# A change to a kernel

A Trainium2 kernel in raw Bass. Each change is traced through the code before it is run; then its result is given, and at the end why.

## The inputs

From the reference program:

~~~python
kernel_name = 'mk_macaron_d1_jaxref_r4_9a4957'
~~~

The reference program's inputs, by name, type and shape:

~~~text
L0_attn_x: float32 [4, 1024, 256]
L0_attn_ln_w: float32 [256]
L0_attn_ln_b: float32 [256]
L0_attn_W_in: float32 [256, 1120]
L0_attn_conv_w: float32 [4, 1, 544]
L0_attn_conv_b: float32 [544]
L0_attn_A_log: float32 [64]
L0_attn_Dp: float32 [64]
L0_attn_dt_bias: float32 [64]
L0_attn_rms_w: float32 [512]
L0_attn_W_out: float32 [512, 256]
L0_ffn_router_w: float32 [8, 256]
L0_ffn_w1: float32 [8, 256, 512]
L0_ffn_w2: float32 [8, 512, 256]
~~~

## The kernel

This version passes the check below. Parts that the changes do not touch are left out, as marked.

~~~python
import math
from contextlib import ExitStack
import concourse.bass as bass
from concourse import mybir
F32, F16 = mybir.dt.float32, mybir.dt.float16
U32, I32 = mybir.dt.uint32, mybir.dt.int32
ALU = mybir.AluOpType
ACT = mybir.ActivationFunctionType
AX = mybir.AxisListType
ds = bass.ds
P = 128
B, T, D = 4, 1024, 256
E, HID = 8, 512
QT = P // B
NT = B * T // P
KD, KH = D // P, HID // P
CAP = B * T + P
NS = 2 * NT + E
WSCALE = 64.0
EPS = 1e-5
DI, DS_, DC, NH = 512, 16, 4, 64
HP = DI // NH
NB = DI // P
C_ID, C_INC, C_GT, C_BLK, C_HALF, C_QM, C_BM, C_IOTA, C_ECAP, C_TRI, C_TAB = range(11)
STAGE = 2
ARENA = 8 * 1024
CLAMP = -110.0
DOWN = 2.0 ** -20
A_LOG_MAX = 88.0
C_W = [P, P, P, B * DS_, P, QT, B, E, E, 1, NS]
C_OFF = [sum(C_W[:i]) for i in range(len(C_W) + 1)]
V_LNW, V_LNB, V_CW, V_CB, V_RMS, V_DTB, V_DP, V_AL = range(8)
V_W = [KD, KD, (NB + 1) * DC, NB + 1, NB, NH, NH, NH]
V_OFF = [sum(V_W[:i]) for i in range(len(V_W) + 1)]
RUN = dict.fromkeys(("var", "rstd", "count_ps", "pad", "table", "slots"), 1)
# ... lines 36 to 40 left out
TABLE_STEPS = 43
class Chain:
    def __init__(self, eng, sem, per_tile, before=0):
        self.eng, self.sem, self.per, self.before = eng, sem, per_tile, before
    def at(self, tile):
        self.base, self.n = tile * self.per + self.before * self.per, 0
    def link(self, ins):
        self.n += 1
        ins.then_inc(self.sem, 1)
        self.eng.wait_ge(self.sem, self.base + self.n)
    def done(self):
        assert self.n == self.per, (self.n, self.per)
def build(nc, a, out):
    with ExitStack() as ctx:
        def sb(name, shape, dt=F32):
            return ctx.enter_context(nc.sbuf_tensor(name, shape, dt))
        def sem(name):
            return ctx.enter_context(nc.semaphore(name))
        banks = [ctx.enter_context(nc.psum_tensor(f"bank{i}", [P, 512], F32)) for i in range(8)]
        X = sb("X", [P, NT * D])
# ... lines 61 to 65 left out
        def const(i, n=None):
            return cst[:, C_OFF[i]:C_OFF[i] + (n or C_W[i])]
# ... lines 68 to 73 left out
        disp = nc.dram_tensor("disp", (E * CAP, 2 * D), F16, kind="Internal").ap()
        yrows = nc.dram_tensor("yrows", (NS * P, D), F32, kind="Internal").ap()
        arena = sb("arena", [P, ARENA])
        used = [0]
        def carve(cols, dt=F32, rows=P):
            n = cols * (1 if dt != F16 else 0) or cols // 2
            at, used[0] = used[0], used[0] + n
            assert used[0] <= ARENA, used[0]
            v = arena[0:rows, at:at + n]
            return v if dt == F32 else v.bitcast(dt)
# ... lines 84 to 133 left out
        R = [carve(NH * QT) for p in range(2)]
# ... lines 135 to 139 left out
        wo = sb("wo", [P, NB * D])
# ... lines 141 to 145 left out
        U = [sb(f"U{p}", [P, (NB + 1) * B * (QT + DC - 1)]) for p in range(2)]
        cv = sb("cv", [P, (NB + 1) * P])
        th = sb("th", [P, (NB + 1) * P])
# ... lines 149 to 163 left out
        y1 = sb("y1", [P, DI])
        y2 = sb("y2", [P, DI])
        tz = sb("tz", [P, DI])
        gz = [sb(f"gz{p}", [P, DI]) for p in range(2)]
        G = sb("G", [P, DI])
        GT = carve(DI)
# ... lines 170 to 172 left out
        mss = sb("mss", [P, 3])
        s = {}
        def S(name):
            if name not in s:
                s[name] = sem(name)
            return s[name]
        def hold(eng, name):
            eng.sem_inc(S(f"held_{name}"), 1)
        def Xk(k):
            return X[:, ds(k * D, D)] if not isinstance(k, int) else X[:, k * D:(k + 1) * D]
        def row(t, k, n):
            return t[:, ds(k * n, n)]
        xv = a["x"].rearrange("b (k t) d -> k b t d", t=QT)
        ov = out.rearrange("b (k t) d -> k b t d", t=QT)
        NCHUNK = E * KD * HID // 2048
# ... lines 188 to 205 left out
        def split_weights(dve, act):
            n = 0
            for w in (w1, w2):
                for c in range(NCHUNK):
                    hi, lo = (w[h][:, c * 2048:(c + 1) * 2048] for h in "hl")
                    if act:
                        act.wait_ge(S(f"stage_in{n % 2}"), 32 * (n // 2 + 1))
                        act.activation(hi, stage[n % 2][:, :], ACT.Copy, scale=WSCALE).then_inc(S("high_done"), 1)
                    else:
                        dve.wait_ge(S("high_done"), n + 1)
# ... lines 216 to 231 left out
        def pool_rstd(pool, r):
            if r == 0:
                pool.memset(mhalf[:, :], -0.5).then_inc(S("mhalf_set"), 1)
                pool.memset(zrow[:, :], 0.0).then_inc(S("zrow_set"), 1)
            pool.wait_ge(S("mhalf_set"), 1)
            pool.wait_ge(S("var"), 1 + r * RUN["var"])
            pool.tensor_tensor(rstd[:, :], var[:, :], mhalf[:, :], ALU.pow).then_inc(S("rstd"), 1)
# ... lines 239 to 322 left out
        def route_act(act, r):
            if r == 0:
                act.sem_inc(S("drow_free"), 2)
            with act.Fori(0, NT // 2) as i:
                for p in range(2):
                    k = i * 2 + p
                    act.wait_ge(S("xh"), k + 1 + r * RUN["xh"])
                    act.wait_ge(S("drow_free"), k + 1 + r * RUN["drow_free"])
                    act.activation(drow[p][:, 0:D], xh[p][:, :], ACT.Copy).then_inc(S("hi"), 1)
                    act.wait_ge(S("xt_ps"), k + 1 + r * RUN["xt_ps"])
                    act.activation(xT[p][:, :], banks[p][:, 0:D], ACT.Copy).then_inc(S("xt"), 1)
                    act.wait_ge(S("lo"), k + 1 + r * RUN["lo"])
                    act.wait_ge(S("hi"), k + 1 + r * RUN["hi"])
# ... lines 336 to 382 left out
        def experts_sync(sp, r):
            sp.wait_ge(S("padded"), 16 * E + r * RUN["padded"])
            sp.wait_ge(S("table"), 1 + r * RUN["table"])
            if r == 0:
                sp.sem_inc(S("xin_free"), 2)
            with sp.Fori(0, NS // 2) as i:
                for p in range(2):
                    t = i * 2 + p
                    at = sp.value_load(tabi[0:1, ds(t + NS, 1)], min_val=0, max_val=E * CAP - P)
                    sp.wait_ge(S("xin_free"), t + 1 + r * RUN["xin_free"])
                    sp.dma_start(xin[p][:, :], disp[ds(at, P), :]).then_inc(S(f"xin_{p}"), 16)
        def experts_store(pool, r):
            with pool.Fori(0, NS // 2) as i:
                for p in range(2):
                    t = i * 2 + p
                    pool.wait_ge(S("ysb"), t + 1 + r * RUN["ysb"])
                    pool.dma_start(yrows[ds(t * P, P), :], ysb[p][:, :]).then_inc(S(f"yst_{p}"), 16)
        def experts_pe(pe, r):
            pe.wait_ge(S("table"), 1 + r * RUN["table"])
            def turn(i, p, t):
                pe.wait_ge(S(f"xin_{p}"), i * 16 + 16 + r * RUN["xin"])
                pe.wait_ge(S("xth_free"), t + 1 + r * RUN["xth_free"])
                for c in range(4):
                    m = pe.transpose(banks[p].bitcast(F16)[:, c * P:(c + 1) * P], xin[p][:, c * P:(c + 1) * P], ident16)
                m.then_inc(S("turned"), 1)
            def up(p, t):
                e = pe.value_load(tabi[0:1, ds(t, 1)], min_val=0, max_val=E - 1)
                pe.wait_ge(S("xth"), t + 1 + r * RUN["xth"])
                pe.wait_ge(S("h_free"), t + 1 + r * RUN["h_free"])
                for m in range(KH):
                    o = banks[2 + p][:, m * P:(m + 1) * P]
                    for c in range(KD):
                        hi, lo = xTh[p][:, c * P:(c + 1) * P], xTh[p][:, (KD + c) * P:(KD + c + 1) * P]
                        for n, (w, x) in enumerate((("h", hi), ("h", lo), ("l", hi))):
                            mm = pe.matmul(o, w1[w][:, ds(e * (KD * HID) + (c * HID + m * P), P)], x,
                                           start=c == 0 and n == 0, stop=c == KD - 1 and n == 2)
                mm.then_inc(S("up"), 1)
            def down(p, t):
                e = pe.value_load(tabi[0:1, ds(t, 1)], min_val=0, max_val=E - 1)
                pe.wait_ge(S("hl"), t + 1 + r * RUN["hl"])
                pe.wait_ge(S("y_free"), t + 1 + r * RUN["y_free"])
                o = banks[4 + p][:, 0:D]
                for c in range(KH):
                    hi, lo = hh[p][:, c * P:(c + 1) * P], hl[p][:, c * P:(c + 1) * P]
                    for n, (x, w) in enumerate(((hi, "h"), (hi, "l"), (lo, "h"))):
                        mm = pe.matmul(o, x, w2[w][:, ds(e * (KH * D) + c * D, D)],
                                       start=c == 0 and n == 0, stop=c == KH - 1 and n == 2)
                mm.then_inc(S("down"), 1)
# ... lines 431 to 445 left out
        def experts_act(act, r):
            def relu(p, t):
                act.wait_ge(S("up"), t + 1 + r * RUN["up"])
                act.wait_ge(S("hl_free"), t + 1 + r * RUN["hl_free"])
                act.activation(hr[p][:, :], banks[2 + p][:, :], ACT.Relu, scale=1.0 / WSCALE).then_inc(S("hr"), 1)
                act.wait_ge(S("hr"), t + 1 + r * RUN["hr"])
                act.sem_inc(S("h_free"), 1)
                act.wait_ge(S("hh_free"), t + 1 + r * RUN["hh_free"])
                act.activation(hh[p][:, :], hr[p][:, :], ACT.Square).then_inc(S("hh"), 1)
            def yout(p, t, i):
                act.wait_ge(S("down"), t + 1 + r * RUN["down"])
                act.sem_inc(S("hh_free"), 1)
                if not isinstance(i, int) or i:
                    act.wait_ge(S(f"yst_{p}"), i * 16 + r * RUN["yst"])
                act.activation(ysb[p][:, :], banks[4 + p][:, 0:D], ACT.Copy).then_inc(S("ysb"), 1)
                act.wait_ge(S("ysb"), t + 1 + r * RUN["ysb"])
                act.sem_inc(S("y_free"), 1)
# ... lines 463 to 466 left out
            def pair(i):
                relu(1, i * 2 + 1)
                yout(0, i * 2, i)
                relu(0, i * 2 + 2)
                yout(1, i * 2 + 1, i)
# ... lines 472 to 479 left out
            def take(p, t):
                dve.wait_ge(S("turned"), t + 1 + r * RUN["turned"])
                dve.sem_inc(S("xin_free"), 1)
                dve.tensor_copy(xTh[p][:, :], banks[p].bitcast(F16)[:, 0:4 * P]).then_inc(S("xth"), 1)
            def low(p, t):
                dve.wait_ge(S("hr"), t + 1 + r * RUN["hr"])
                dve.sem_inc(S("xth_free"), 1)
                dve.tensor_tensor(hq[p][:, :], hr[p][:, :], hr[p][:, :], ALU.mult).then_inc(S("hq"), 1)
                dve.wait_ge(S("hq"), t + 1 + r * RUN["hq"])
                dve.wait_ge(S("hh"), t + 1 + r * RUN["hh"])
                dve.tensor_tensor(hl[p][:, :], hq[p][:, :], hh[p][:, :], ALU.subtract).then_inc(S("hl"), 1)
                dve.wait_ge(S("hl"), t + 1 + r * RUN["hl"])
                dve.sem_inc(S("hl_free"), 1)
# ... lines 493 to 517 left out
        def combine_dve(dve, r):
            with dve.Fori(0, NT // 2) as i:
                for p in range(2):
                    k = i * 2 + p
                    dve.wait_ge(S(f"yg_{p}"), i * 32 + 32 + r * RUN["yg"])
                    for j in range(2):
                        dve.scalar_tensor_tensor(out=Xk(k), in0=yg[p][j][:, :], scalar=wts[:, ds(k * 2 + j, 1)],
                                                 in1=Xk(k), op0=ALU.mult, op1=ALU.add).then_inc(S("xnew"), 1)
                        dve.wait_ge(S("xnew"), k * 2 + (j + 1) + r * RUN["xnew"])
                    dve.sem_inc(S("yg_free"), 1)
        def vc(i, j=0, n=None):
            return vec[:, V_OFF[i] + j:V_OFF[i] + j + (n or V_W[i])]
        def heads(ap, n):
            return ap.unsqueeze(2).to_broadcast([ap.shape[0], NH, n])
        def by_head(ap):
            return ap.rearrange("p (h e) -> p h e", h=NH)
        def taps(p, lo, n):
            return U[p][:, :].rearrange("p (j b t) -> p j b t", b=B, t=QT + DC - 1)[:, :, :, lo:lo + n]
        def mamba_load(sp):
            for t, name in ((wz, "wz"), (wx, "wx"), (wbc, "wbc"), (wdt, "wdt"), (wo, "wo")):
                sp.dma_start(t[:, :].rearrange("p (c n) -> p c n", n=a[name].shape[1]),
                             a[name].rearrange("(c p) n -> p c n", p=P)).then_inc(S("m_in"), 16)
            sp.dma_start(vec[:, :], a["vectors"]).then_inc(S("m_in"), 16)
        def pipeline(eng, turn):
            turn(-2, "A")
            turn(-1, "AB")
            turn(0, "ABC")
            turn(1, "ABCD")
            with eng.Fori(1, NT // 2 - 1) as n:
                turn(n * 2, "ABCD", 0)
                turn(n * 2 + 1, "ABCD", 1)
            turn(NT - 2, "BCD")
            turn(NT - 1, "CD")
            turn(NT, "D")
        def after(eng, name, count):
            if not isinstance(count, int) or count > 0:
                eng.wait_ge(S(name), count)
        def parity(i, odd):
            return (i if odd is None else odd) % 2
        NTAP = DC * (NB + 1)
        GRP = NH // 4 * QT
        def mamba_dve(dve):
# ... lines 560 to 569 left out
            def combine(k, p):
                ca.at(k)
                dve.wait_ge(S(f"yg_{p}"), k * 16 + (32 - 16 * p))
                for j in range(2):
                    ca.link(dve.scalar_tensor_tensor(out=Xk(k), in0=yg[p][j][:, :], scalar=wts[:, ds(k * 2 + j, 1)],
                                                     in1=Xk(k), op0=ALU.mult, op1=ALU.add))
                dve.sem_inc(S("yg_free"), 1)
                ca.link(dve.bn_stats(ma[:, 0:6], Xk(k)))
                hold(dve, "dve")
                ca.link(dve.bn_aggr(ma[:, 6:8], ma[:, 0:6]))
                dve.tensor_scalar(ma[:, 8:9], ma[:, 7:8], EPS, None, ALU.add).then_inc(S("m_va"), 1)
            def norm(k, p):
                dve.wait_ge(S("m_ra"), k + 1)
                ca.link(dve.tensor_scalar(xm[:, :], Xk(k), ma[:, 6:7], ma[:, 9:10], ALU.subtract, ALU.mult))
                ca.link(dve.bn_stats(mb[:, 0:6], xm[:, :]))
                hold(dve, "dve")
                ca.link(dve.bn_aggr(mb[:, 6:8], mb[:, 0:6]))
                dve.tensor_scalar(mb[:, 8:9], mb[:, 7:8], EPS, None, ALU.add).then_inc(S("m_vb"), 1)
            def norm2(k, p):
                ca.link(dve.tensor_tensor(Xk(k), Xk(k), xm[:, :], ALU.add))
                ca.done()
                dve.wait_ge(S("m_rb"), k + 1)
                dve.tensor_scalar(xn[:, :], xm[:, :], mb[:, 6:7], mb[:, 9:10], ALU.subtract, ALU.mult)\
                    .then_inc(S("m_xn"), 1)
            def dt_in(k, p):
                dve.wait_ge(S("m_dtp"), k + 1)
                dve.tensor_tensor(v, banks[0][:, 2 * P:2 * P + NH], vc(V_DTB), ALU.add).then_inc(S("m_v"), 1)
                dve.wait_ge(S("m_v"), k + 1)
                dve.scalar_tensor_tensor(out=nab, in0=v, scalar=-1.0, in1=v, op0=ALU.mult, op1=ALU.min)\
                    .then_inc(S("m_nab"), 1)
# ... lines 600 to 616 left out
            def conv(k, p):
                dve.wait_ge(S("m_U"), k + 1)
                dve.wait_ge(S("m_hist"), k + 1)
                for c in range(DC):
                    for j in range(NB + 1):
                        o = cv[:, j * P:(j + 1) * P].rearrange("p (b t) -> p b t", t=QT)
                        u = taps(p, c, QT)[:, j]
                        if c == 0:
                            m = dve.tensor_scalar(o, u, vc(V_CW, j * DC, 1), vc(V_CB, j, 1), ALU.mult, ALU.add)
                        else:
                            dve.wait_ge(S("m_tap"), k * NTAP + ((c - 1) * (NB + 1) + j + 1))
                            m = dve.scalar_tensor_tensor(out=o, in0=u, scalar=vc(V_CW, j * DC + c, 1), in1=o,
                                                         op0=ALU.mult, op1=ALU.add)
                        m.then_inc(S("m_tap"), 1)
            def silu(k, p):
                dve.wait_ge(S("m_th"), k + 1)
                cb_.link(dve.scalar_tensor_tensor(out=th[:, :], in0=th[:, :], scalar=1.0, in1=cv[:, :],
                                                  op0=ALU.add, op1=ALU.mult))
                n = B * DS_
                dve.tensor_tensor(bm[:, :], th[0:n, NB * P:], const(C_HALF)[0:n, :], ALU.mult).then_inc(S("m_g"), 1)
                dve.tensor_tensor(cm[p][:, :], th[n:2 * n, NB * P:], const(C_HALF)[n:2 * n, :], ALU.mult)\
                    .then_inc(S("m_g"), 1)
            def cbs(k, p):
                dve.wait_ge(S("m_cbp"), k + 1)
                dve.tensor_copy(bt[p][:, :], banks[2][:, 0:B * DS_])
                cb_.link(dve.tensor_reduce(cbr[:, :], banks[2][:, P:2 * P].rearrange("p (b t) -> p t b", b=B), AX.X, ALU.add))
                dve.tensor_tensor(cb[p][:, :], cbr[:, :], const(C_QM), ALU.mult).then_inc(S("m_cb"), 1)
                dve.wait_ge(S("m_xs"), k + 1)
                cb_.link(dve.tensor_tensor(by_head(dtx[p][:, :]), by_head(xs[p][:, :]), heads(dt_[p][:, :], HP), ALU.mult))
                dve.sem_inc(S("m_dtx"), 1)
                cb_.done()
            def carried(k, p):
                dve.wait_ge(S("m_tz"), k + 1)
                dve.scalar_tensor_tensor(out=gz[p][:, :], in0=tz[:, :], scalar=1.0, in1=banks[3][:, :],
                                         op0=ALU.add, op1=ALU.mult).then_inc(S("m_gz"), 1)
                dve.wait_ge(S("m_ee"), k + 1)
                dve.tensor_tensor(by_head(dtxw[:, :]), by_head(dtx[p][:, :]), heads(ee[:, NH:2 * NH], HP), ALU.mult)\
                    .then_inc(S("m_dtxw"), 1)
                dve.wait_ge(S("m_inter"), k + 1)
                dve.tensor_tensor(by_head(yi[p][:, :]), by_head(banks[7][:, :]), heads(ee[:, 0:NH], HP), ALU.mult)\
                    .then_inc(S("m_yi"), 1)
            def state(k, p):
                dve.wait_ge(S("m_sp"), k + 1)
                dve.wait_ge(S("m_Hd"), k + 1)
                dve.tensor_tensor(Hs[:, :], Hs[:, :], banks[7][0:B * DS_, :], ALU.add).then_inc(S("m_state"), 1)
            def decays(k, p, lo):
                for g in (lo, lo + 1):
                    dve.wait_ge(S("m_L"), k * 4 + (g + 1))
                    u = R[p][:, g * GRP:(g + 1) * GRP].rearrange("p (h t) -> p h t", t=QT)
                    dve.tensor_tensor(u, u, cb[p][:, :].unsqueeze(1).to_broadcast([P, NH // 4, QT]), ALU.mult)\
                        .then_inc(S("m_M"), 1)
            def gate(k, p):
                cd.at(k)
                dve.wait_ge(S("m_t1"), k + 1)
                cd.link(dve.tensor_tensor(yi[p][:, :], yi[p][:, :], xd[:, :], ALU.add))
                dve.tensor_tensor(G[:, :], yi[p][:, :], gz[p][:, :], ALU.mult).then_inc(S("m_G"), 1)
            def finish(k, p):
                dve.wait_ge(S("m_o"), k + 1)
                dve.wait_ge(S("m_rr"), k + 1)
                cd.link(dve.scalar_tensor_tensor(out=Xk(k), in0=banks[3][:, 0:D], scalar=mss[:, 2:3], in1=Xk(k),
                                                 op0=ALU.mult, op1=ALU.add))
                dve.sem_inc(S("m_x"), 1)
                cd.done()
            def turn(i, parts, odd=None):
                p = parity(i, odd)
                if "C" in parts:
                    carried(i, p)
                if "B" in parts:
                    dt_out(i + 1, 1 - p)
                if "C" in parts:
                    state(i, p)
                if "A" in parts:
                    combine(i + 2, p)
                if "C" in parts:
                    decays(i, p, 0)
                if "A" in parts:
                    norm(i + 2, p)
                if "D" in parts:
                    gate(i - 1, 1 - p)
                if "C" in parts:
                    decays(i, p, 2)
                if "A" in parts:
                    norm2(i + 2, p)
                if "B" in parts:
                    conv(i + 1, 1 - p)
                if "D" in parts:
                    finish(i - 1, 1 - p)
                if "A" in parts:
                    dt_in(i + 2, p)
                if "B" in parts:
                    silu(i + 1, 1 - p)
                    cbs(i + 1, 1 - p)
            pipeline(dve, turn)
        def mamba_pool(pool):
            pool.wait_ge(S("m_in"), 16 * 6)
            pool.wait_ge(S("slots"), 1)
            for p in range(2):
                pool.wait_ge(S(f"yst_{p}"), 16 * (NS // 2))
            pool.memset(taps(1, QT, DC - 1), 0.0).then_inc(S("m_hist_set"), 1)
            pool.sem_inc(S("yg_free"), 2)
            def gather(k, p):
                pool.wait_ge(S("yg_free"), k + 1)
                hold(pool, "pool")
                pool.tensor_copy(gi[p][:, :], row(slots, k, 2)).then_inc(S("gi"), 1)
                pool.wait_ge(S("gi"), k + 1)
                hold(pool, "pool")
                for j in range(2):
                    pool.indirect_dma_start(yg[p][j][:, :], None, yrows,
                                            bass.IndirectOffsetOnAxis(ap=gi[p][:, j:j + 1], axis=0))\
                        .then_inc(S(f"yg_{p}"), 16)
            def power(sem_in, sem_out, ap_in, ap_out, k):
                pool.wait_ge(S(sem_in), k + 1)
                hold(pool, "pool")
                pool.tensor_tensor(ap_out, ap_in, mhalf[:, 0:1], ALU.pow).then_inc(S(sem_out), 1)
            def history(k, p):
                pool.wait_ge(S("m_U"), k) if not isinstance(k, int) or k else pool.wait_ge(S("m_hist_set"), 1)
                after(pool, "m_tap", (k - 1) * NTAP)
                hold(pool, "pool")
                for j in range(NB + 1):
                    m = pool.tensor_copy(taps(p, 0, DC - 1)[:, j], taps(1 - p, QT, DC - 1)[:, j])
                m.then_inc(S("m_hist"), 1)
            def exponents(k, p):
                pool.wait_ge(S("m_a"), k + 1)
                after(pool, "m_intra", (k - 1) * 2)
                hold(pool, "pool")
                for g in range(4):
                    n = NH // 8
                    pairs = a_[p][:, (g // 2) * (NH // 2):(g // 2 + 1) * (NH // 2)].rearrange("p (x r) -> p r x", x=2)
                    pool.tensor_tensor(R[p][:, g * GRP:(g + 1) * GRP].rearrange("p (r x t) -> p r x t", x=2, t=QT),
                                       pairs[:, g % 2 * n:(g % 2 + 1) * n].unsqueeze(3).to_broadcast([P, n, 2, QT]),
                                       const(C_QM).unsqueeze(1).unsqueeze(1).to_broadcast([P, n, 2, QT]), ALU.mult)\
                        .then_inc(S("m_R"), 1)
            def state(k, p):
                pool.wait_ge(S("m_yi"), k + 1)
                hold(pool, "pool")
                pool.tensor_tensor(by_head(Hs[:, :]), by_head(Hs[:, :]), heads(dd[:, :], HP), ALU.mult)\
                    .then_inc(S("m_Hd"), 1)
            def skip_path(k, p):
                after(pool, "m_G", k)
                hold(pool, "pool")
                pool.tensor_tensor(by_head(xd[:, :]), by_head(xs[p][:, :]), heads(vc(V_DP), HP), ALU.mult)\
                    .then_inc(S("m_xd"), 1)
                pool.wait_ge(S("m_xd"), k + 1)
                pool.wait_ge(S("m_y2"), k * (16 * NMOVE) + 16 * NMOVE)
                hold(pool, "pool")
                pool.tensor_tensor(xd[:, :], xd[:, :], y2[:, :], ALU.add).then_inc(S("m_t1"), 1)
            def rms(k, p):
                pool.wait_ge(S("m_ss"), k + 1)
                hold(pool, "pool")
                pool.tensor_scalar(mss[:, 1:2], mss[:, 0:1], 1.0 / DI, 4.0 * EPS, ALU.mult, ALU.add)\
                    .then_inc(S("m_ms"), 1)
                power("m_ms", "m_rr", mss[:, 1:2], mss[:, 2:3], k)
            def turn(i, parts, odd=None):
                p = parity(i, odd)
                if "A" in parts:
                    gather(i + 2, p)
                if "C" in parts:
                    state(i, p)
                if "A" in parts:
                    power("m_va", "m_ra", ma[:, 8:9], ma[:, 9:10], i + 2)
                if "B" in parts:
                    exponents(i + 1, 1 - p)
                if "D" in parts:
                    skip_path(i - 1, 1 - p)
                if "A" in parts:
                    power("m_vb", "m_rb", mb[:, 8:9], mb[:, 9:10], i + 2)
                    history(i + 2, p)
                if "D" in parts:
                    rms(i - 1, 1 - p)
            pipeline(pool, turn)
        NMOVE = B * 4
        def mamba_sync(sp):
            def move(k):
                sp.wait_ge(S("m_y1"), k + 1)
                after(sp, "m_t1", k)
                for j in range(4):
                    for b in range(B):
                        sp.dma_start(y2[b * QT:(b + 1) * QT, j * P:(j + 1) * P], y1[j * QT:(j + 1) * QT, b * P:(b + 1) * P])\
                            .then_inc(S("m_y2"), 16)
            move(0)
            with sp.Fori(1, NT) as k:
                move(k)
        def mamba_act(act):
            act.wait_ge(S("m_in"), 16 * 6)
            act.wait_ge(S("m_alog"), 1)
            act.activation(negA[:, :], negA[:, :], ACT.Exp).then_inc(S("m_expA"), 1)
            def normed(k, p):
                act.wait_ge(S("m_xT"), k + 1)
                for c in range(KD):
                    m = act.activation(xnT[p][:, c * P:(c + 1) * P], banks[0][:, c * P:(c + 1) * P], ACT.Identity,
                                       scale=vc(V_LNW, c, 1), bias=vc(V_LNB, c, 1))
                m.then_inc(S("m_xnT"), 1)
            def channels(k, p):
                act.wait_ge(S("m_up"), k + 1)
                act.activation(taps(p, DC - 1, QT)[:, 0:NB], banks[1][:, :].rearrange("p (j b t) -> p j b t", b=B, t=QT),
                               ACT.Copy).then_inc(S("m_U1"), 1)
                act.activation(taps(p, DC - 1, QT)[:, NB], banks[2][:, 0:P].rearrange("p (b t) -> p b t", t=QT),
                               ACT.Copy).then_inc(S("m_U"), 1)
            def turn(i, parts, odd=None):
                p = parity(i, odd)
                if "B" in parts:
                    act.wait_ge(S("m_nab"), i + 2)
                    act.activation(dv[:, 2 * NH:3 * NH], dv[:, NH:2 * NH], ACT.Exp).then_inc(S("m_e"), 1)
                if "C" in parts:
                    act.wait_ge(S("m_z"), i + 1)
                    act.activation(tz[:, :], banks[3][:, :], ACT.Tanh, scale=0.5).then_inc(S("m_tz"), 1)
                    act.wait_ge(S("m_ep"), i + 1)
                    act.activation(ee[:, :], banks[0][:, 0:2 * NH], ACT.Exp)
                    act.activation(dd[:, :], banks[0][0:B * DS_, 2 * NH:3 * NH], ACT.Exp).then_inc(S("m_ee"), 1)
                    for g in range(4):
                        act.wait_ge(S("m_Lp"), i * 4 + (g + 1))
                        act.activation(R[p][:, g * GRP:(g + 1) * GRP], banks[4 + g % 2][:, :], ACT.Exp)\
                            .then_inc(S("m_L"), 1)
                        if g == 1:
                            act.wait_ge(S("m_dtx"), i + 1)
                            after(act, "m_intra", i * 2)
                            for b in range(B):
                                m = act.activation(bd.rearrange("p (h b e) -> p h b e", b=B, e=HP)[:, :, b, :],
                                                   by_head(dtx[p][:, :]), ACT.Copy, scale=const(C_BM)[:, b:b + 1])
                            m.then_inc(S("m_bd"), 1)
                if "D" in parts:
                    act.wait_ge(S("m_G"), i)
                    act.activation(tz[:, :], G[:, :], ACT.Square, accum_out=mss[:, 0:1]).then_inc(S("m_ss"), 1)
                    act.wait_ge(S("m_GTp"), i)
                    for j in range(NB):
                        m = act.activation(GT[:, j * P:(j + 1) * P], banks[1][:, j * P:(j + 1) * P], ACT.Copy,
                                           scale=vc(V_RMS, j, 1))
                    m.then_inc(S("m_GT"), 1)
                if "A" in parts:
                    normed(i + 2, p)
                    channels(i + 2, p)
                if "C" in parts:
                    after(act, "m_y2", i * (16 * NMOVE))
                    for g in range(2):
                        act.wait_ge(S("m_intra"), i * 2 + (g + 1))
                        for n in range(2):
                            for x in range(2):
                                j = 2 * g + x
                                o = y1[j * QT:(j + 1) * QT, :].rearrange("t (b r e) -> t r b e", b=B, e=HP)
                                u = banks[6 + n][j * QT:(j + 1) * QT, :].rearrange("t (r x b e) -> t r x b e", x=2, b=B, e=HP)
                                m = act.activation(o[:, n * 8:(n + 1) * 8], u[:, :, x], ACT.Copy)
                    m.then_inc(S("m_y1"), 1)
                if "B" in parts:
                    act.wait_ge(S("m_tap"), (i + 2) * NTAP)
                    act.activation(th[:, :], cv[:, :], ACT.Tanh, scale=0.5).then_inc(S("m_th"), 1)
                    act.wait_ge(S("m_xsp"), i + 2)
                    after(act, "m_xd", i)
                    act.activation(xs[1 - p][:, :], banks[4][:, :], ACT.Copy, scale=0.5).then_inc(S("m_xs"), 1)
            pipeline(act, turn)
        def mamba_pe(pe):
            pe.wait_ge(S("m_in"), 16 * 6)
            def proj(o, w, n, lo, xp, tokens_first):
                for c in range(KD):
                    x = xnT[xp][:, c * P:(c + 1) * P]
                    ww = w[:, c * n + lo:c * n + lo + (n if tokens_first else P)]
                    m = pe.matmul(o, x if tokens_first else ww, ww if tokens_first else x, start=c == 0, stop=c == KD - 1)
                return m
            def gate_in(k, p):
                after(pe, "m_x", k - 1)
                proj(banks[3][:, :], wz, DI, 0, p, True).then_inc(S("m_z"), 1)
            def sums(k, p):
                pe.wait_ge(S("m_a"), k + 1)
                if not (isinstance(k, int) and k == NT - 1):
                    pe.wait_ge(S("m_v"), k + 2)
                pe.matmul(banks[0][:, 0:NH], const(C_INC), a_[p][:, :], start=True, stop=True)
                pe.matmul(banks[0][:, NH:2 * NH], const(C_GT), a_[p][:, :], start=True, stop=True)
                pe.matmul(banks[0][0:B * DS_, 2 * NH:3 * NH], const(C_BLK), a_[p][:, :], start=True, stop=True)\
                    .then_inc(S("m_ep"), 1)
            def inter(k, p):
                pe.wait_ge(S("m_state"), k + 1)
                after(pe, "m_y1", k)
                pe.matmul(banks[7][:, :], cm[p][:, :], Hs[:, :], start=True, stop=True).then_inc(S("m_inter"), 1)
            def decays(k, p, gs):
                for g in gs:
                    pe.wait_ge(S("m_R"), k * 4 + (g + 1))
                    if g >= 2:
                        pe.wait_ge(S("m_L"), k * 4 + (g - 1))
                    elif g == 0:
                        pe.wait_ge(S("m_xs"), k + 1)
                    pe.matmul(banks[4 + g % 2][:, :], const(C_GT), R[p][:, g * GRP:(g + 1) * GRP], start=True, stop=True)\
                        .then_inc(S("m_Lp"), 1)
            def state(k, p):
                pe.wait_ge(S("m_yi"), k + 1)
                pe.wait_ge(S("m_dtxw"), k + 1)
                pe.matmul(banks[7][0:B * DS_, :], bt[p][:, :], dtxw[:, :], start=True, stop=True).then_inc(S("m_sp"), 1)
            def intra(k, p, g):
                if g == 0:
                    pe.wait_ge(S("m_bd"), k + 1)
                    pe.wait_ge(S("m_state"), k + 2)
                    after(pe, "m_y1", k)
                pe.wait_ge(S("m_M"), k * 4 + (2 * g + 2))
                mv_ = R[p].rearrange("p (g r c) -> p g r c", g=2, c=2 * QT)
                bv = bd.rearrange("p (g x r c) -> p g r x c", g=2, x=2, c=B * HP)
                for r in range(NH // 4):
                    n, c = r // 8, r % 8
                    m = pe.matmul(banks[6 + n][2 * g * QT:2 * (g + 1) * QT, c * 64:(c + 1) * 64], mv_[:, g, r], bv[:, g, r],
                                  start=True, stop=True)
                m.then_inc(S("m_intra"), 1)
            def turned_gate(k, p):
                pe.wait_ge(S("m_G"), k + 1)
                if not (isinstance(k, int) and k >= NT - 2):
                    pe.wait_ge(S("m_U1"), k + 3)
                for j in range(NB):
                    m = pe.transpose(banks[1][:, j * P:(j + 1) * P], G[:, j * P:(j + 1) * P], ident)
                m.then_inc(S("m_GTp"), 1)
            def project_out(k, p):
                pe.wait_ge(S("m_GT"), k + 1)
                if not (isinstance(k, int) and k == NT - 1):
                    pe.wait_ge(S("m_gz"), k + 2)
                for j in range(NB):
                    m = pe.matmul(banks[3][:, 0:D], GT[:, j * P:(j + 1) * P], wo[:, j * D:(j + 1) * D],
                                  start=j == 0, stop=j == NB - 1)
                m.then_inc(S("m_o"), 1)
            def turned_norm(k, p):
                pe.wait_ge(S("m_xn"), k + 1)
                after(pe, "m_ee", k - 1)
                for c in range(KD):
                    m = pe.transpose(banks[0][:, c * P:(c + 1) * P], xn[:, c * P:(c + 1) * P], ident)
                m.then_inc(S("m_xT"), 1)
            def project_in(k, p):
                pe.wait_ge(S("m_xnT"), k + 1)
                proj(banks[0][:, 2 * P:2 * P + NH], wdt, NH, 0, p, True).then_inc(S("m_dtp"), 1)
                after(pe, "m_cb", k - 1)
                proj(banks[2][:, 0:P], wbc, P, 0, p, False)
                after(pe, "m_GT", k - 2)
                for j in range(NB):
                    m = proj(banks[1][:, j * P:(j + 1) * P], wx, DI, j * P, p, False)
                m.then_inc(S("m_up"), 1)
            def turned_channels(k, p):
                pe.wait_ge(S("m_g"), k * 2 + 2)
                after(pe, "m_L", k * 4)
                for j in range(NB):
                    m = pe.transpose(banks[4][:, j * P:(j + 1) * P], th[:, j * P:(j + 1) * P], ident)
                m.then_inc(S("m_xsp"), 1)
                n = B * DS_
                if not (isinstance(k, int) and k == NT - 1):
                    pe.wait_ge(S("m_U"), k + 2)
                pe.matmul(banks[2][:, P:2 * P], bm[:, :], cm[p][:, :], start=True, stop=True)
                pe.transpose(banks[2][:, 0:n], bm[:, :], ident[0:n, 0:n]).then_inc(S("m_cbp"), 1)
            def turn(i, parts, odd=None):
                p = parity(i, odd)
                if "C" in parts:
                    gate_in(i, p)
                    sums(i, p)
                    inter(i, p)
                    decays(i, p, (0, 1))
                    state(i, p)
                    decays(i, p, (2, 3))
                if "D" in parts:
                    turned_gate(i - 1, 1 - p)
                if "A" in parts:
                    turned_norm(i + 2, p)
                if "C" in parts:
                    intra(i, p, 0)
                if "D" in parts:
                    project_out(i - 1, 1 - p)
                if "A" in parts:
                    project_in(i + 2, p)
                if "C" in parts:
                    intra(i, p, 1)
                if "B" in parts:
                    turned_channels(i + 1, 1 - p)
            pipeline(pe, turn)
        def store_out(sp, r):
            for g in range(4):
                n = NT // 4
                sp.wait_ge(S("xnew"), 2 * n * (g + 1)) if STAGE > 1 else sp.wait_ge(S("m_x"), n * (g + 1))
                for b in range(B):
                    sp.dma_start(out[b].rearrange("(k t) d -> t k d", t=QT)[:, g * n:(g + 1) * n, :],
                                 X[b * QT:(b + 1) * QT, g * n * D:(g + 1) * n * D].rearrange("t (k d) -> t k d", d=D))\
                        .then_inc(S("stored"), 16)
            sp.wait_ge(S("stored"), 16 * B * 4)
        block = ctx.enter_context(nc.Block())
        @block.sync
        def _(sp):
            sync_load(sp)
            mamba_load(sp)
            experts_sync(sp, 0)
            mamba_sync(sp)
            if STAGE > 1:
                experts_sync(sp, 1)
            store_out(sp, 1)
        @block.scalar
        def _(act):
            split_weights(None, act)
            route_act(act, 0)
            experts_act(act, 0)
            mamba_act(act)
            if STAGE > 1:
                route_act(act, 1)
                experts_act(act, 1)
        @block.gpsimd
        def _(pool):
            pool_rstd(pool, 0)
            route_pool(pool, 0)
            experts_store(pool, 0)
            mamba_pool(pool)
            if STAGE > 1:
                pool_rstd(pool, 1)
                route_pool(pool, 1)
                experts_store(pool, 1)
                combine_pool(pool, 1)
        @block.vector
        def _(dve):
            dve.wait_ge(S("x_in"), 16 * B)
            stats(dve, 0)
            split_weights(dve, None)
            route_dve(dve, 0)
            experts_dve(dve, 0)
            mamba_dve(dve)
            if STAGE > 1:
                stats(dve, 1)
                route_dve(dve, 1)
                experts_dve(dve, 1)
                combine_dve(dve, 1)
        @block.tensor
        def _(pe):
            route_pe(pe, 0)
            experts_pe(pe, 0)
            mamba_pe(pe)
            if STAGE > 1:
                route_pe(pe, 1)
                experts_pe(pe, 1)
# ... lines 1040 to 1044 left out
    parts = {
        C_ID: p == q,
        C_INC: same & (p <= q),
        C_GT: same & (p > q),
        C_BLK: p // QT == (np.arange(B * DS_)[None, :] // DS_),
        C_HALF: 0.5 * (p % (B * DS_) // DS_ == q // QT),
# ... lines 1051 to 1060 left out
def kernel(**inputs):
# ... lines 1062 to 1066 left out
    W = g["attn_W_in"]
    channels = np.concatenate([np.arange(DI), DI + np.arange(2 * DS_).reshape(2, 1, DS_).repeat(B, 1).ravel()])
# ... lines 1069 to 1082 left out
    a = {k: nc.dram_tensor(f"in_{k}", v.shape, mybir.dt.from_np(v.dtype), kind="ExternalInput").ap()
         for k, v in arrays.items()}
    out = nc.dram_tensor("out", (B, T, D), F32, kind="ExternalOutput").ap()
# ... lines 1086 to 1089 left out
~~~

## The check

Each version is built for the chip and then run in the instruction-level simulator with its race detector on. The run must end, and the outputs must be finite and agree with the reference within bounds. A version can fail by a data race, a semaphore race, a deadlock, NaN or inf, wrong values, a read of memory that it has not written, or a refusal by the build. The simulator fills memory that was never written with NaN and refuses most reads of bytes that still belong to an earlier tile.

## Change 1, to the kernel above

~~~diff
--- before.py
+++ after.py
@@ -645,10 +645,11 @@
                 cb_.link(dve.tensor_tensor(by_head(dtx[p][:, :]), by_head(xs[p][:, :]), heads(dt_[p][:, :], HP), ALU.mult))
                 dve.sem_inc(S("m_dtx"), 1)
                 cb_.done()
-            def carried(k, p):
+            def gate_in(k, p):
                 dve.wait_ge(S("m_tz"), k + 1)
                 dve.scalar_tensor_tensor(out=gz[p][:, :], in0=tz[:, :], scalar=1.0, in1=banks[3][:, :],
                                          op0=ALU.add, op1=ALU.mult).then_inc(S("m_gz"), 1)
+            def carried(k, p):
                 dve.wait_ge(S("m_ee"), k + 1)
                 dve.tensor_tensor(by_head(dtxw[:, :]), by_head(dtx[p][:, :]), heads(ee[:, NH:2 * NH], HP), ALU.mult)\
                     .then_inc(S("m_dtxw"), 1)
@@ -673,7 +674,7 @@
             def finish(k, p):
                 dve.wait_ge(S("m_o"), k + 1)
                 dve.wait_ge(S("m_rr"), k + 1)
-                cd.link(dve.scalar_tensor_tensor(out=Xk(k), in0=banks[3][:, 0:D], scalar=mss[:, 2:3], in1=Xk(k),
+                cd.link(dve.scalar_tensor_tensor(out=Xk(k), in0=banks[5][:, 0:D], scalar=mss[:, 2:3], in1=Xk(k),
                                                  op0=ALU.mult, op1=ALU.add))
                 dve.sem_inc(S("m_x"), 1)
                 cd.done()
@@ -691,21 +692,23 @@
                     decays(i, p, 0)
                 if "A" in parts:
                     norm(i + 2, p)
-                if "D" in parts:
-                    gate(i - 1, 1 - p)
                 if "C" in parts:
                     decays(i, p, 2)
                 if "A" in parts:
                     norm2(i + 2, p)
+                if "C" in parts:
+                    gate_in(i, p)
                 if "B" in parts:
                     conv(i + 1, 1 - p)
                 if "D" in parts:
-                    finish(i - 1, 1 - p)
+                    gate(i - 1, 1 - p)
                 if "A" in parts:
                     dt_in(i + 2, p)
                 if "B" in parts:
                     silu(i + 1, 1 - p)
                     cbs(i + 1, 1 - p)
+                if "D" in parts:
+                    finish(i - 1, 1 - p)
             pipeline(dve, turn)
         def mamba_pool(pool):
             pool.wait_ge(S("m_in"), 16 * 6)
@@ -776,20 +779,20 @@
                     power("m_va", "m_ra", ma[:, 8:9], ma[:, 9:10], i + 2)
                 if "B" in parts:
                     exponents(i + 1, 1 - p)
-                if "D" in parts:
-                    skip_path(i - 1, 1 - p)
                 if "A" in parts:
                     power("m_vb", "m_rb", mb[:, 8:9], mb[:, 9:10], i + 2)
                     history(i + 2, p)
                 if "D" in parts:
+                    skip_path(i - 1, 1 - p)
                     rms(i - 1, 1 - p)
             pipeline(pool, turn)
         NMOVE = B * 4
         def mamba_sync(sp):
             def move(k):
-                sp.wait_ge(S("m_y1"), k + 1)
                 after(sp, "m_t1", k)
                 for j in range(4):
+                    if j % 2 == 0:
+                        sp.wait_ge(S("m_y1"), k * 2 + (j // 2 + 1))
                     for b in range(B):
                         sp.dma_start(y2[b * QT:(b + 1) * QT, j * P:(j + 1) * P], y1[j * QT:(j + 1) * QT, b * P:(b + 1) * P])\
                             .then_inc(S("m_y2"), 16)
@@ -812,14 +815,22 @@
                                ACT.Copy).then_inc(S("m_U1"), 1)
                 act.activation(taps(p, DC - 1, QT)[:, NB], banks[2][:, 0:P].rearrange("p (b t) -> p b t", t=QT),
                                ACT.Copy).then_inc(S("m_U"), 1)
+            def out_of_heads(k, p, g):
+                after(act, "m_y2", k * (16 * NMOVE))
+                act.wait_ge(S("m_intra"), k * 2 + (g + 1))
+                for n in range(2):
+                    for x in range(2):
+                        j = 2 * g + x
+                        o = y1[j * QT:(j + 1) * QT, :].rearrange("t (b r e) -> t r b e", b=B, e=HP)
+                        u = banks[6 + n][j * QT:(j + 1) * QT, :].rearrange("t (r x b e) -> t r x b e", x=2, b=B, e=HP)
+                        m = act.activation(o[:, n * 8:(n + 1) * 8], u[:, :, x], ACT.Copy)
+                m.then_inc(S("m_y1"), 1)
             def turn(i, parts, odd=None):
                 p = parity(i, odd)
                 if "B" in parts:
                     act.wait_ge(S("m_nab"), i + 2)
                     act.activation(dv[:, 2 * NH:3 * NH], dv[:, NH:2 * NH], ACT.Exp).then_inc(S("m_e"), 1)
                 if "C" in parts:
-                    act.wait_ge(S("m_z"), i + 1)
-                    act.activation(tz[:, :], banks[3][:, :], ACT.Tanh, scale=0.5).then_inc(S("m_tz"), 1)
                     act.wait_ge(S("m_ep"), i + 1)
                     act.activation(ee[:, :], banks[0][:, 0:2 * NH], ACT.Exp)
                     act.activation(dd[:, :], banks[0][0:B * DS_, 2 * NH:3 * NH], ACT.Exp).then_inc(S("m_ee"), 1)
@@ -834,6 +845,19 @@
                                 m = act.activation(bd.rearrange("p (h b e) -> p h b e", b=B, e=HP)[:, :, b, :],
                                                    by_head(dtx[p][:, :]), ACT.Copy, scale=const(C_BM)[:, b:b + 1])
                             m.then_inc(S("m_bd"), 1)
+                    act.wait_ge(S("m_z"), i + 1)
+                    act.activation(tz[:, :], banks[3][:, :], ACT.Tanh, scale=0.5).then_inc(S("m_tz"), 1)
+                if "A" in parts:
+                    normed(i + 2, p)
+                if "C" in parts:
+                    out_of_heads(i, p, 0)
+                if "A" in parts:
+                    channels(i + 2, p)
+                if "C" in parts:
+                    out_of_heads(i, p, 1)
+                if "B" in parts:
+                    act.wait_ge(S("m_tap"), (i + 2) * NTAP)
+                    act.activation(th[:, :], cv[:, :], ACT.Tanh, scale=0.5).then_inc(S("m_th"), 1)
                 if "D" in parts:
                     act.wait_ge(S("m_G"), i)
                     act.activation(tz[:, :], G[:, :], ACT.Square, accum_out=mss[:, 0:1]).then_inc(S("m_ss"), 1)
@@ -842,23 +866,7 @@
                         m = act.activation(GT[:, j * P:(j + 1) * P], banks[1][:, j * P:(j + 1) * P], ACT.Copy,
                                            scale=vc(V_RMS, j, 1))
                     m.then_inc(S("m_GT"), 1)
-                if "A" in parts:
-                    normed(i + 2, p)
-                    channels(i + 2, p)
-                if "C" in parts:
-                    after(act, "m_y2", i * (16 * NMOVE))
-                    for g in range(2):
-                        act.wait_ge(S("m_intra"), i * 2 + (g + 1))
-                        for n in range(2):
-                            for x in range(2):
-                                j = 2 * g + x
-                                o = y1[j * QT:(j + 1) * QT, :].rearrange("t (b r e) -> t r b e", b=B, e=HP)
-                                u = banks[6 + n][j * QT:(j + 1) * QT, :].rearrange("t (r x b e) -> t r x b e", x=2, b=B, e=HP)
-                                m = act.activation(o[:, n * 8:(n + 1) * 8], u[:, :, x], ACT.Copy)
-                    m.then_inc(S("m_y1"), 1)
                 if "B" in parts:
-                    act.wait_ge(S("m_tap"), (i + 2) * NTAP)
-                    act.activation(th[:, :], cv[:, :], ACT.Tanh, scale=0.5).then_inc(S("m_th"), 1)
                     act.wait_ge(S("m_xsp"), i + 2)
                     after(act, "m_xd", i)
                     act.activation(xs[1 - p][:, :], banks[4][:, :], ACT.Copy, scale=0.5).then_inc(S("m_xs"), 1)
@@ -872,7 +880,7 @@
                     m = pe.matmul(o, x if tokens_first else ww, ww if tokens_first else x, start=c == 0, stop=c == KD - 1)
                 return m
             def gate_in(k, p):
-                after(pe, "m_x", k - 1)
+                after(pe, "m_gz", k)
                 proj(banks[3][:, :], wz, DI, 0, p, True).then_inc(S("m_z"), 1)
             def sums(k, p):
                 pe.wait_ge(S("m_a"), k + 1)
@@ -884,7 +892,7 @@
                     .then_inc(S("m_ep"), 1)
             def inter(k, p):
                 pe.wait_ge(S("m_state"), k + 1)
-                after(pe, "m_y1", k)
+                after(pe, "m_y1", k * 2)
                 pe.matmul(banks[7][:, :], cm[p][:, :], Hs[:, :], start=True, stop=True).then_inc(S("m_inter"), 1)
             def decays(k, p, gs):
                 for g in gs:
@@ -893,6 +901,8 @@
                         pe.wait_ge(S("m_L"), k * 4 + (g - 1))
                     elif g == 0:
                         pe.wait_ge(S("m_xs"), k + 1)
+                    else:
+                        after(pe, "m_x", k - 1)
                     pe.matmul(banks[4 + g % 2][:, :], const(C_GT), R[p][:, g * GRP:(g + 1) * GRP], start=True, stop=True)\
                         .then_inc(S("m_Lp"), 1)
             def state(k, p):
@@ -903,7 +913,7 @@
                 if g == 0:
                     pe.wait_ge(S("m_bd"), k + 1)
                     pe.wait_ge(S("m_state"), k + 2)
-                    after(pe, "m_y1", k)
+                    after(pe, "m_y1", k * 2)
                 pe.wait_ge(S("m_M"), k * 4 + (2 * g + 2))
                 mv_ = R[p].rearrange("p (g r c) -> p g r c", g=2, c=2 * QT)
                 bv = bd.rearrange("p (g x r c) -> p g r x c", g=2, x=2, c=B * HP)
@@ -914,17 +924,17 @@
                 m.then_inc(S("m_intra"), 1)
             def turned_gate(k, p):
                 pe.wait_ge(S("m_G"), k + 1)
-                if not (isinstance(k, int) and k >= NT - 2):
-                    pe.wait_ge(S("m_U1"), k + 3)
+                if not (isinstance(k, int) and k >= NT - 3):
+                    pe.wait_ge(S("m_U1"), k + 4)
                 for j in range(NB):
                     m = pe.transpose(banks[1][:, j * P:(j + 1) * P], G[:, j * P:(j + 1) * P], ident)
                 m.then_inc(S("m_GTp"), 1)
             def project_out(k, p):
                 pe.wait_ge(S("m_GT"), k + 1)
                 if not (isinstance(k, int) and k == NT - 1):
-                    pe.wait_ge(S("m_gz"), k + 2)
+                    pe.wait_ge(S("m_L"), k * 4 + 8)
                 for j in range(NB):
-                    m = pe.matmul(banks[3][:, 0:D], GT[:, j * P:(j + 1) * P], wo[:, j * D:(j + 1) * D],
+                    m = pe.matmul(banks[5][:, 0:D], GT[:, j * P:(j + 1) * P], wo[:, j * D:(j + 1) * D],
                                   start=j == 0, stop=j == NB - 1)
                 m.then_inc(S("m_o"), 1)
             def turned_norm(k, p):
@@ -938,7 +948,7 @@
                 proj(banks[0][:, 2 * P:2 * P + NH], wdt, NH, 0, p, True).then_inc(S("m_dtp"), 1)
                 after(pe, "m_cb", k - 1)
                 proj(banks[2][:, 0:P], wbc, P, 0, p, False)
-                after(pe, "m_GT", k - 2)
+                after(pe, "m_GT", k - 3)
                 for j in range(NB):
                     m = proj(banks[1][:, j * P:(j + 1) * P], wx, DI, j * P, p, False)
                 m.then_inc(S("m_up"), 1)
@@ -956,26 +966,26 @@
             def turn(i, parts, odd=None):
                 p = parity(i, odd)
                 if "C" in parts:
-                    gate_in(i, p)
                     sums(i, p)
                     inter(i, p)
                     decays(i, p, (0, 1))
                     state(i, p)
                     decays(i, p, (2, 3))
+                    gate_in(i, p)
+                if "A" in parts:
+                    turned_norm(i + 2, p)
+                if "C" in parts:
+                    intra(i, p, 0)
+                if "A" in parts:
+                    project_in(i + 2, p)
+                if "C" in parts:
+                    intra(i, p, 1)
                 if "D" in parts:
                     turned_gate(i - 1, 1 - p)
-                if "A" in parts:
-                    turned_norm(i + 2, p)
-                if "C" in parts:
-                    intra(i, p, 0)
+                if "B" in parts:
+                    turned_channels(i + 1, 1 - p)
                 if "D" in parts:
                     project_out(i - 1, 1 - p)
-                if "A" in parts:
-                    project_in(i + 2, p)
-                if "C" in parts:
-                    intra(i, p, 1)
-                if "B" in parts:
-                    turned_channels(i + 1, 1 - p)
             pipeline(pe, turn)
         def store_out(sp, r):
             for g in range(4):
~~~

### Trace

1. Hunks in order.
 - DVE: the `gz` write leaves `carried` for a new `gate_in(k, p)` (`m_tz`, `tz`, bank 3, `m_gz`).
 - `finish` reads bank 5 in place of bank 3.
 - DVE turn: `gate_in(i)` after `norm2`, then `conv`, `gate(i-1)`, `dt_in`, `silu`, `cbs`, `finish(i-1)`.
 - Pool turn: `skip_path` moves behind `history`.
 - Sync: `m_y1` now counts 2 per tile; waits `k*2+1` before j=0, `k*2+2` before j=2.
 - ACT: `out_of_heads` split by g; Tanh to `tz` moves behind the four L exps and bd; `th` moves ahead of the D part.
 - PE: `gate_in` waits `m_gz`; `inter` and `intra` wait `m_y1` at `k*2`; `decays` g=1 waits `m_x`; `turned_gate` waits `m_U1` at `k+4`, skipped from `NT-3`; `project_out` uses bank 5 and waits `m_L` at `k*4+8`; `project_in` waits `m_GT` at `k-3`; turn reordered.
 Numbers: NT=32, QT=32, NMOVE=16.

2. Bank 3. PE `gate_in(i)` writes it after `m_gz >= i`, raised by DVE `gate_in(i-1)`, which had waited `m_tz >= i`. Both earlier readers, ACT Tanh and DVE, are therefore done. For i=0 there is no wait, and none of mamba's work has touched bank 3; the write is later than before. `project_out` no longer writes the bank, so the dropped `m_x` wait there guards nothing.

3. Bank 5. Does `project_out` overwrite L data? In turn i, k=i-1, so the wait is `(i-1)*4+8 = 4i+4`: all four exps of turn i have completed. Turn 1: 8. Turn 31: k=30, 128, equal to 4*32. Turn 32: k=31, no `m_L` wait, but `m_GT >= 32` comes from ACT after all its exps, and ACT is strict FIFO.
 The next writer is `decays(i+1, g=1)`: `after(pe, "m_x", k - 1)` gives `m_x >= i`, and `finish(i-1)` makes it i. Turn 1: 0, no wait, and no project_out has run yet; exp (0, g=3) is covered since `intra(0,0,1)` waited `m_M >= 4`, which follows `m_L`. Turn 2: 1, from `finish(0)` in turn 1. The `else` catches only g=1; g=3 follows it and waits `m_L >= 4k+2`.

4. Bank 1. Now `project_in(i+2)` precedes `turned_gate(i-1)`. `project_in` waits `m_GT >= i-1`, from the GT copy of tile i-2 in turn i-1. Turn 2, k=4: `m_GT >= 1`, tile 0, done in turn 1. `turned_gate(i-1)` waits `m_U1 >= i+3`, which `channels(i+2)` of the same turn raises, earlier in ACT order than the D part. Turn 1: 4, from channels(3). Turn 29 is dynamic: 28+4=32, from channels(31). Turn 30 is k=29, skipped, and has no A. There, the earlier GT(28) read is covered by `project_out(28)`, which waited `m_GT >= 29`.
 In turns without D, `project_in(1)` must follow channels(0): it waits `m_xnT >= 2`, and `normed(1)` follows channels(0) on ACT.

5. `tz`. Square in the D part also writes it. It waits `m_G >= i`, raised by `gate(i-1)`, which follows `gate_in(i)` on DVE. So the Tanh value has been read. Turn 0 has no D: does Tanh(1) overwrite `tz` too early? ACT in turn 0 waits `m_tap >= 2*NTAP`, from conv(1), issued after `gate_in(0)`. Ordered.

6. `gz`. The old PE wait on `m_gz` at `k+2` also told DVE through `m_o` that the `gz` write had landed. Is `gate(31)` in turn 32 left with an unobserved same-engine write? Inside `gate`, `cd.link` on the `yi` add waits for that later DVE instruction's completion before `G` is computed. VectorE's queue is strict FIFO according to the Trainium skill's TensorE page, and the explicit completion wait stands between the `gz` write and its read. The memory hazard of back-to-back DVE ops is thus met.

7. `y1`, `y2`, `m_y1`. `out_of_heads(k,0)` writes rows 0-63, g=1 rows 64-127. Sync j=0,1 read rows 0-63 after `2k+1`; j=2,3 read the rest after `2k+2`. Tile 0: 1, 2; tile 31: 63, 64. ACT's `m_y2 >= 256k` precedes each rewrite. By the second such wait `move(k)` may already have incremented the semaphore. Could that fill the count for `move(k-1)`? No: sync first waits `m_t1 >= k`, and `skip_path(k-1)` had waited for the full 256k.
 Scaled PE waits `m_y1 >= 2k` mean both halves of tile k-1 are out of banks 6 and 7. ACT reading g=0 while PE writes g=1 uses partitions 0-63 against 64-127; the Trainium skill's PSUM page has different quadrants of one bank run clean, and zero regions are per quadrant.

8. `xnT[p]`. PE `gate_in(i)` reads it later than before, and ACT `normed(i+2)` overwrites it. ACT waits `m_z >= i+1` for Tanh first, hence ordered.

9. `U`. `channels(i+2)` is now before the D waits. Against conv(i): ACT waited `m_tap >= (i+1)*NTAP` in turn i-1. Against Pool's read in `history(i+1)`: Pool issues `m_ra` for i+2 afterwards, and its completion needs every core, each working its own partitions in order; then norm, norm2, `m_xn`, `m_xT`, `normed` lead to `channels`. Moving history ahead of skip_path keeps this order.

10. `G`, `GT`, `mss`, `xs`. `gate(i-1)` follows `finish(i-2)`, which waited `m_o` and `m_rr`, so transposes, Square and rms of tile i-2 are done. ACT rewrites `GT` after `m_GTp >= i`, and PE issued that after `project_out(i-2)`. `xs` still waits `m_xd >= i`, with `skip_path(i-1)` in Pool's turn i. `th` was read by PE before the `m_xsp` that ACT awaited in the previous turn.

11. Cycle hunt, turn i. DVE reaches norm2 needing only Pool powers and L exps; PE runs decays, `gate_in` (previous `m_gz`), turned_norm (`m_xn`). ACT does tz, normed, out_of_heads 0 after PE's intra 0, channels after project_in, out_of_heads 1, th after conv(i+1). conv needs `m_U >= i+2` and `m_hist >= i+2`, both from turn i-1. `gate(i-1)` needs `m_t1`, from tile i-1's moves, whose `m_y1` came in ACT turn i-1. Then Square and turned_gate, GT; silu needs `m_th`, already given; turned_channels, `m_xsp`, xs, cbs; project_out; finish. Each edge points backwards. Turns 30, 31, 32 only drop parts. Chain `cd` still has gate then finish in one turn, with no other tile between; `cb_` and `ca` keep their order.

12. dt_out, the chains' setup and the route/expert code are partly left out; the change leaves their order alone. The second round starts from `stats` on DVE after `finish(31)`, which had observed bank 5.

13. Weighing: no race, lost count or cycle found. The riskiest new access is `project_out` into bank 5, shared with the decays; `pe.wait_ge(S("m_L"), k * 4 + 8)` and `after(pe, "m_x", k - 1)` close it on both sides. The arithmetic is unchanged, so a pass is expected.

Verdict before the run: it passes the check (chance of passing: 88 in 100).

### Result

The version passed the check.

## Why change 1 passed

A near version failed with a data race:

~~~text
PsumBankConflict: PSUM bank conflict (core 0): PE WRITE(bank1) and the earlier Activation READ(bank1) both use PSUM bank 1, partitions 0-31, and nothing orders them: the earlier instruction is Activation instruction #377 and engine PE is only synchronized with Activation instructions through #372.
Prior Instruction I-510 : ACT Activation wait:S[m_up]>=4 out=[dt.float32@U1_set+3:[[700, 128], [35, 16], [1, 32]]] in=[dt.float32@bank1_set:[[512, 128], [1, 512]], 0, 1, 0] func=ActivationFunctionType.Copy  update:S[m_U1]++1
[cut]
~~~

From that version to this one:

~~~diff
--- before.py
+++ after.py
@@ -925,6 +925,6 @@
             def turned_gate(k, p):
                 pe.wait_ge(S("m_G"), k + 1)
-                if not (isinstance(k, int) and k >= NT - 2):
-                    pe.wait_ge(S("m_U1"), k + 3)
+                if not (isinstance(k, int) and k >= NT - 3):
+                    pe.wait_ge(S("m_U1"), k + 4)
                 for j in range(NB):
                     m = pe.transpose(banks[1][:, j * P:(j + 1) * P], G[:, j * P:(j + 1) * P], ident)
~~~

The reordering is most exposed at PSUM bank 1. PE now issues `project_in(i + 2, p)` before `turned_gate(i - 1, 1 - p)`, so the transposes must wait until ACT's `channels(i + 2)` has copied bank 1 out. With k = i-1, that copy raises `m_U1` to i+3 = k+4, and `pe.wait_ge(S("m_U1"), k + 4)` waits for exactly that.

The near version waited for `k + 3`, which covers only `channels(i + 1)`. Its message shows the result: an Activation read of bank 1 with `wait:S[m_up]>=4`, output in `U1_set` and update `S[m_U1]++1`. That is `channels(3, 1)` in turn 1. The PE write is likely a transpose of `turned_gate(0)`, which waited for 3 where 4 was needed. PE was "only synchronized with Activation instructions through #372", while the read is #377.

The skip bound moves with the count. At k = 28 the wait is 32, the last value that `m_U1` reaches. From k = 29 = `NT - 3` no further channels copy exists. In the other direction, `after(pe, "m_GT", k - 3)` holds `project_in` behind the GT copy of tile i-2. The rule deciding the case is the message's: two engines on one PSUM bank and the same partitions need an order. The Trainium skill's PSUM page states the same hazard per bank and quadrant.

On a chip. No chip run of this version is shown, and a pass in the simulator leaves that open.

The trace in hindsight. The forecast was right. Step 4 decided it: it derived `m_U1 >= i+3` and checked turn 1 (4), turn 29 (32) and the skip at k = 29. Step 13 named bank 5 as the riskiest access, but the near run shows bank 1; step 4 had already closed that.

Step 11 is false in "DVE reaches norm2 needing only Pool powers and L exps". Before `norm2`, DVE also waits on `m_ee`, `m_inter`, `m_sp`, `m_Hd` and `yg_{p}`, besides the left-out `dt_out`. Those printed waits are also met, so the conclusion stands. The pass settles, for the simulator, the cycle hunt and the ordering of bank 5. Step 12 left the omitted code unjudged; the cycle hunt also crosses the left-out `dt_out`.

To carry over. When a reordering moves a PE write to a shared PSUM bank behind a newer tile's fill of that bank, recount the wait on the reader's semaphore and its end-of-loop skip bound by the same number of tiles.
